# A change to a kernel

A Trainium2 kernel in raw Bass. Each change is traced through the code before it is run; then its result is given, and at the end why.

## The inputs

From the reference program:

~~~python
kernel_name = 'mk_flamingo_gated_d1_seqx_r4_ab3ac4'
~~~

The reference program's inputs, by name, type and shape:

~~~text
x: float32 [4, 512, 512]
ctx_2048: float32 [4, 512, 512]
g_xattn: float32 [1]
g_ffn: float32 [1]
L0_ffn_Wg: float32 [512, 8]
L0_ffn_w1: float32 [8, 512, 2048]
L0_ffn_w2: float32 [8, 2048, 512]
~~~

## The kernel

This version passes the check below. Parts that the changes do not touch are left out, as marked.

~~~python
from contextlib import ExitStack
import concourse.bass as bass
from concourse import mybir
F32 = mybir.dt.float32
F16 = mybir.dt.float16
BF16 = mybir.dt.bfloat16
I32 = mybir.dt.int32
ALU = mybir.AluOpType
ACT = mybir.ActivationFunctionType
X = mybir.AxisListType.X
P = 128
B, T, D = 4, 512, 512
E, F = 8, 2048
S = B * T
C = 640
MT = T // P
NT = S // P
KD = D // P
NF = F // P
NS = C // P
WIDE = 512
FULL = WIDE // P
REST = C - WIDE
PART = 32
# ... lines 25 to 34 left out
GROUPS = ((0, 8), (8, 12), (12, 16))
W1_TILES = (0, 1, 3, 7)
NORMS = ((0, 4), (4, 8), (8, 12), (12, 15), (15, 16))
# ... lines 38 to 40 left out
W_LEAST = 2.0 ** -100
NORM_LEAST = 2.0 ** -60
GATE_SCALE = 2.0 ** 14
# ... lines 44 to 49 stand in the diff
def alone(eng, sem):
    eng.sem_inc(sem, 1)
class Chain:
    def __init__(self, eng, sem, base, steps):
        self.eng, self.sem, self.base, self.steps, self.n = eng, sem, base, steps, 0
    def step(self, ins):
        ins.then_inc(self.sem, 1)
        self.n += 1
        self.eng.wait_ge(self.sem, self.base + self.n)
    def end(self):
        assert self.n == self.steps, (self.n, self.steps)
def build(nc, x, ctx_in, g_xattn, g_ffn, wg, w1, w2, out, xsplit, lists):
    with ExitStack() as stack:
        def sb(name, shape, dt):
            return stack.enter_context(nc.sbuf_tensor(name, shape, dt))
# ... lines 65 to 73 left out
        w1_t = w1.rearrange("e (k p) f -> e p k f", p=P)
# ... lines 75 to 78 left out
        w1_stage = sb("w1_stage", [P, KD, F], F32)
        w2_stage = sb("w2_stage", [P, NF, D], F32)
        w1_split = sb("w1_split", [P, 2, KD, F], F16)
        KB = 256
        region = sb("region", [P, 102 * KB], F32)
        def cut(start_kib, kib, dt=F32):
            piece = region[:, start_kib * KB:(start_kib + kib) * KB]
            return piece if dt == F32 else piece.bitcast(dt)
        w2_split = cut(0, 32, F16).rearrange("p (h f d) -> p h f d", h=2, f=NF)
        hidden = cut(32, 32, F16).rearrange("p (h f c) -> p h f c", h=2, f=NF)
        hidden_rest = cut(64, 8, F16).rearrange("p (h f r c) -> p h f r c", h=2, r=PARTS, f=NF)
        rest_rows = cut(64, 8, F16).rearrange("p (h n) -> p h n", h=2)[:, :, 0:NF * PART]
        xT = cut(72, 10, F16).rearrange("p (j c) -> p j c", j=2 * KD)
        x_slots = cut(82, 10, F16).rearrange("p (s c) -> p s c", s=NS)
# ... lines 93 to 104 left out
        c_most_diag = small[0:JC, 2 * P:2 * P + JC]
        c_most = small[0:JC, 2 * P + JC:2 * P + JC + 1]
        c_deq, c_up, x_deq, x_up = (
# ... lines 108 to 113 stand in the diff
            return piece if dt == F32 else piece.bitcast(dt)
        xqT = [room(8, 8), xqT_odd]
# ... lines 116 to 119 left out
        ident16 = sb("ident16", [P, P], F16)
        before = sb("before", [P, P], F16)
# ... lines 122 to 124 left out
        slot_iota = sb("slot_iota", [P, C], F16)
# ... lines 126 to 142 left out
        std2_b = sb("std2_b", [P, NT], F32)
        rstd_b = sb("rstd_b", [P, NT], F32)
# ... lines 145 to 150 stand in the diff
        marks = sb("marks", [P, NT, 1], F16)
        notes = sb("notes", [P, 2, NT, 2], F32)
# ... lines 153 to 158 left out
        slot_now = sb("slot_now", [P, NT], F32)
        found = sb("found", [P, NS, 3], F32)
        empty = sb("empty", [P, NS], F32)
        row_next = sb("row_next", [P, NS], I32)
        back_next = sb("back_next", [P, NS], I32)
        back_now = sb("back_now", [P, NS], I32)
        unscale_now = sb("unscale_now", [P, 2], F32)
# ... lines 166 to 171 stand in the diff
        spare = sb("spare", [P, 2], F32)
        peak_all = sb("peak_all", [P, 2], F32)
# ... lines 174 to 178 left out
        mm1 = [ps(f"mm1_{i}", [P, 2, 512], F32) for i in range(2)]
        mm2 = [ps(f"mm2_{i}", [P, D], F32) for i in range(2)]
        marks_ps = ps("marks_ps", [P, 512], F32)
        xT_ps = ps("xT_ps", [P, 2 * KD, P], F16)
        def products(f):
            return mm1[0][:, f % 2, :]
# ... lines 185 to 191 left out
        prod = [mm2[0][:, :], mm2[1][:, :]]
        rest_columns = cut(64, 8, F16).rearrange("p (h n) -> p h n", h=2)
        w2_rows = cut(0, 32, F16).rearrange("p (h n) -> p h n", h=2)
        def rest_piece(h, c):
# ... lines 196 to 201 stand in the diff
            return [i0 <= i < i1 for i0, i1 in NORMS].index(True)
        def logits_of(g):
# ... lines 204 to 206 left out
        xT_banks = [xT_ps, mm2[0][:, :].bitcast(F16).rearrange("p (j t) -> p j t", j=2 * KD)]
# ... lines 208 to 211 left out
        place_ps = mm1[0][:, 0, 0:(NT + 1) * E].rearrange("p (i e) -> p i e", i=NT + 1)
# ... lines 213 to 216 left out
        def first_onehot(i):
            if i < FIRST_KEPT:
                return cut(32, 8, F16)[:, i * C:(i + 1) * C]
            return cut(48, 16, F16)[:, (i - FIRST_KEPT) * C:(i - FIRST_KEPT + 1) * C]
        found_ps = marks_ps[:, 0:NS * 3].rearrange("p (s c) -> p s c", s=NS)
        names = """consts_in gains_in w1_in0 w1_in1 w1_in2 w1_in3 w2_in0 w2_in1
        w2_in2 w2_in3 rows_out split_out const_base ident_ready consts tanh_ready prep
        var1 std1_ready centred x_up_ready x_mag_ready x_rounded xT_turned xqT_ready
        ctop ctop_turned ctop_diag ctop_all c_kept c_up_ready c_mag_ready c_rounded
        grammed squared summed sums_read prod_done prod_read mean2 row_squared std2_ready norm_scale xn_ready xn_hi
# ... lines 227 to 233 stand in the diff
        ctx_in_sem = [sem(f"ctx_in{b}") for b in range(B)]
        w1_in = [q[f"w1_in{k}"] for k in range(KD)]
        w2_in = [q[f"w2_in{k}"] for k in range(KD)]
        x_upped = [sem(f"x_upped{b}") for b in range(B)]
        xq_ready = [sem(f"xq_ready{b}") for b in range(B)]
        c_upped = [sem(f"c_upped{b}") for b in range(B)]
        c_ready = [sem(f"c_ready{b}") for b in range(B)]
        split_ready = [sem(f"split_ready{b}") for b in range(B)]
        x_got = [sem(f"x_got{s}") for s in range(NS)]
        acc_got = [sem(f"acc_got{s}") for s in range(NS)]
        xT_in = [sem(f"xT_in{s}") for s in range(NS)]
        rows_back = [sem(f"rows_back{s}") for s in range(NS)]
# ... lines 246 to 249 left out
        def _(sp):
            for b in range(B):
                sp.dma_start(x_all[:, b * MT:(b + 1) * MT, :], x_t[:, b * MT:(b + 1) * MT, :]).then_inc(x_in[b], 16)
                sp.dma_start(ctx[b].rearrange("p (k n) -> p k n", k=KD), ctx_t[b]).then_inc(ctx_in_sem[b], 16)
            def first_w1():
                for k in range(KD):
                    sp.dma_start(w1_stage[:, k, :], w1_t[0, :, k, :]).then_inc(w1_in[k], 16)
            def first_w2():
                for k in range(KD):
                    sp.dma_start(w2_stage[:, WF * k:WF * (k + 1), :],
                                 w2_t[0, :, WF * k:WF * (k + 1), :]).then_inc(w2_in[k], 16)
            def store_split(b, h):
# ... lines 262 to 278 stand in the diff
                for s in range(NS):
                    if s == FULL:
                        sp.wait_ge(q["rest_first"], n)
                        alone(sp, q["sp_passed"])
                        sp.wait_ge(q["rest_more"], n * (PARTS - 1))
                        alone(sp, q["sp_passed"])
                    sp.wait_ge(x_got[s], 16 * n + 16)
                    alone(sp, q["sp_passed"])
                    sp.dma_start_transpose(xT[:, :, s * P:(s + 1) * P], x_slots[:, s, :]).then_inc(xT_in[s], 16)
            def load_w1_part(e, k, after):
                sp.wait_ge(q["w1_lo"], after * KD + k + 1)
                if W1_TILES[k] > 0:
                    alone(sp, q["sp_passed"])
                    sp.wait_ge(q["mm1_done"], after * NF + W1_TILES[k])
                alone(sp, q["sp_passed"])
                sp.dma_start(w1_stage[:, k, :], w1_t[e, :, k, :]).then_inc(w1_in[k], 16)
            def load_w2_part(e, k, after):
                sp.wait_ge(q["w2_lo"], after * NF + WF * (k + 1))
# ... lines 297 to 316 stand in the diff
        @block.gpsimd
        def _(pool):
            for t, v in ((eps4, 4.0 * EPS), (eps_row, 4.0 * D * D * EPS), (unit448, 1.0 / FP8_MAX), (ident32, 0.0), (ones32, 1.0), (ident16, 0.0),
                         (before, 0.0), (ones16, 1.0), (lower_e, 0.0), (spare, 0.0), (zeros, 0.0)):
                last = nc.gpsimd.memset(t[:], v)
            last.then_inc(q["const_base"], 1)
            pool.wait_ge(q["const_base"], 1)
            for t in (ident32, ident16):
                last = nc.gpsimd.affine_select(out=t[:, :], in_=t[:, :], compare_op=ALU.not_equal, fill=1.0, base=0,
                                               pattern=[[-1, P]], channel_multiplier=1)
                if t is ident32:
                    last.then_inc(q["ident_ready"], 1)
            nc.gpsimd.affine_select(out=before[:, :], in_=before[:, :], compare_op=ALU.is_ge, fill=1.0, base=0,
                                    pattern=[[-1, P]], channel_multiplier=1)
            nc.gpsimd.affine_select(out=lower_e[:, :, :], in_=lower_e[:, :, :], compare_op=ALU.is_ge, fill=1.0,
                                    base=0, pattern=[[-1, E], [1, E]], channel_multiplier=0)
# ... lines 333 to 378 left out
            def weight_peak(j, n):
                pool.wait_ge(q[f"peak{j + 1}_in"], n)
                alone(pool, q["pool_passed"])
                nc.gpsimd.partition_all_reduce(peak_all[:, j:j + 1], peak[:, j:j + 1], P,
                                               bass.bass_isa.ReduceOp.max).then_inc(q[f"peak{j + 1}_out"], 1)
            def gather_x(n, first=False):
                pool.wait_ge(q["idx_ready"], n + 1)
                if not first:
# ... lines 387 to 396 stand in the diff
                        acc[:, s, :], None, out_rows,
                        bass.IndirectOffsetOnAxis(ap=row_next[:, s:s + 1], axis=0)).then_inc(acc_got[s], 16)
            def scatter(e, s):
                pool.wait_ge(q["combined"], e * NS + ORDER.index(s) + 2)
                alone(pool, q["pool_passed"])
                pool.indirect_dma_start(
                    out_rows, bass.IndirectOffsetOnAxis(ap=back_now[:, s:s + 1], axis=0), acc[:, s, :], None,
                    bounds_check=S - 1, oob_is_err=False).then_inc(rows_back[s], 16)
# ... lines 405 to 415 stand in the diff
                    need(pool, q["mm1_done"], min(NF, note_after(2 * i + w)))
                    pool.indirect_dma_start(
                        lists, bass.IndirectOffsetOnAxis(ap=goals[:, w, i:i + 1], axis=0), notes[:, w, i, :], None,
                        bounds_check=E * C - 1, oob_is_err=False).then_inc(q["lists_out"], 16)
            pool.wait_ge(q["lists_out"], 16 * 2 * NT)
            pool.dma_start(entries[:, :, :], lists_t[0]).then_inc(q["entries_in"], 16)
            with nc.gpsimd.Fori(0, E - 1) as e:
                weight_peak(0, e + 1)
                pool.wait_ge(q["now_ready"], e * NOW_STEPS + 1)
# ... lines 425 to 439 left out
        def _(pe):
# ... lines 441 to 476 left out
            def router(b, ms=range(MT)):
                for m in ms:
                    i = b * MT + m
                    g = group_of(i)
                    if g == 2:
                        pe.wait_ge(q["xqT_ready"], NT)
                    else:
                        pe.wait_ge(q["c_kept"], B)
                        need(pe, q["logits_read"], min(g, 2))
                    pe.wait_ge(q["xnT_ready"], i + 1)
                    if i == 0:
                        pe.wait_ge(q["consts_in"], 16)
                    bank = mm1[0][:, 1, :] if g >= 2 else spare_ps
                    for k in range(KD):
                        mm = pe.matmul(bank[:, i * E:(i + COPIES) * E], xnT[:, m, k, :],
                                       wg_sb[:, k, :].unsqueeze(1).broadcast_to([P, COPIES, E]),
                                       start=(k == 0), stop=(k == KD - 1), skip_group_check=True)
                    mm.then_inc(q["logits_done"], 1)
            def gram(j, k):
# ... lines 496 to 499 left out
                for c in range(NF):
                    piece = tops[:, c * P:(c + 1) * P]
                    mm = pe.matmul(gram_ps, piece, piece, start=(k == 0 and c == 0), stop=(k == KD - 1 and c == NF - 1),
                                   skip_group_check=True)
                mm.then_inc(q["grammed"], 1)
            def sums(j):
                pe.wait_ge(q["squared"], j + 1)
                pe.matmul(sums_ps, ones32[:, :], squares[:, j:j + 1], start=True, stop=True,
                          skip_group_check=True).then_inc(q["summed"], 1)
            def place(g):
                pe.wait_ge(q["chosen_ready"], g + 1)
                if g == 0:
                    pe.wait_ge(q["xqT_ready"], NT)
                else:
                    pe.wait_ge(q["place_read"], g)
                for j in range(*GROUPS[g]):
                    pe.matmul(place_ps[:, j, :], before[:, :], chosen16[:, j, :], start=(j == 0), stop=False,
                              skip_group_check=True)
                    mm = pe.matmul(place_ps[:, j + 1:NT + 1, :], ones16[:, :],
# ... lines 519 to 540 stand in the diff
            spread_tops(1)
            gram(0, 0)
# ... lines 543 to 589 left out
            attend(3, [3])
            turn_norm(2, [3])
# ... lines 592 to 615 stand in the diff
                        for wh, xh in PASSES:
                            pe.matmul(rest1_flat[:, bass.ds(f * PART, PART)], w1_split[:, wh, k, bass.ds(f * P, P)],
                                      xT[:, xh * KD + k, bass.ds(c * PART + WIDE, PART)],
                                      start=(k == 0 and wh + xh == 0), stop=(k == KD - 1 and wh == 1))
# ... lines 620 to 623 left out
            def first_rows():
                wide = F // PARTS
                for k in range(KD):
                    for wh, xh in PASSES:
                        for g in range(PARTS):
                            mm = pe.matmul(rest1_flat[PART * g:PART * (g + 1), :], xT[:, xh * KD + k, WIDE:WIDE + PART],
# ... lines 630 to 632 left out
            def turn_rows():
                for hh in range(2):
                    for j in range(NF // PARTS):
                        mm = pe.transpose(rest_turns[:, hh, j, :], rest_rows[:, hh, P * j:P * (j + 1)], ident16[:, :])
# ... lines 637 to 667 left out
            def small_rest(e, last):
# ... lines 669 to 673 left out
                for j in range(NF // PARTS):
                    for hh, wh in PASSES:
                        for g in range(PARTS):
                            f = g * (NF // PARTS) + j
                            mm = pe.matmul(rest2[PART * g:PART * (g + 1), :], hidden_rest[:, hh, f, 0, :],
                                           w2_split[:, wh, f, :], start=(j == 0 and hh + wh == 0),
                                           stop=(j == NF // PARTS - 1 and hh == 1))
                mm.then_inc(q["rest2_done"], 1)
            def large_rest(e, last):
# ... lines 683 to 687 left out
                second(e, 1, last, NF // 2, NF)
                pe.wait_ge(q["rest2_read"], e + 1)
                pe.wait_ge(q["rest_lo"], e * PARTS + PARTS + 1)
                second_rest(0, True)
# ... lines 692 to 701 stand in the diff
                            if f == 0 and wh + xh == 0:
# ... lines 703 to 713 stand in the diff
                    no_rest(e, last)
                with pe.Else():
                    some_rest(e, last)
                    with pe.If(load <= WIDE + PART):
                        small_rest(e, last)
                    with pe.Else():
                        large_rest(e, last)
# ... lines 721 to 729 stand in the diff
                return x_all[:, b * MT + m, :]
            def split_w1(n, k):
                act.wait_ge(q["scale1_ready"], n + 1)
                if isinstance(n, int) and k >= 2:
                    act.wait_ge(q["prod_done"], 3 * MT)
                nc.scalar.activation(w1_split[:, 0, k, :], w1_stage[:, k, :], ACT.Copy,
                                     scale=w_scale[:, 0:1]).then_inc(q["w1_hi"], 1)
# ... lines 737 to 742 left out
            def centre(b):
                act.wait_ge(q["var1"], b + 1)
                need(act, q["xT_turned"], (b - 1) * MT)
                for m in range(MT):
                    last = nc.scalar.activation(xq[b % 2][:, m * D:(m + 1) * D], x_tile(b, m), ACT.Identity,
                                                bias=mv[:, b % 2, m, 0:1], scale=-1.0)
                last.then_inc(q["centred"], 1)
            def by_parts(b, ms, scales):
                for j in range(ms[0] * KD, (ms[-1] + 1) * KD):
                    last = nc.scalar.activation(xq[b % 2][:, j * P:(j + 1) * P], xq[b % 2][:, j * P:(j + 1) * P], ACT.Copy,
# ... lines 753 to 809 left out
            def copy_norm(b, ms):
                for m in ms:
                    need(act, q["logits_done"], (b - 1) * MT + m + 1)
                    act.wait_ge(q["xnT_turned"], b * MT + m + 1)
                    nc.scalar.activation(xnT[:, m, :, :], turn_ns[m % 2], ACT.Copy).then_inc(q["xnT_ready"], 1)
            def halve(b, h):
# ... lines 816 to 818 left out
                nc.scalar.activation(xn_split[:, half, 0, :], xn[:, half, :], ACT.Copy).then_inc(q["xn_hi"], 1)
            def keep_logits(g):
                tiles = slice(*GROUPS[g])
                act.wait_ge(q["logits_done"], GROUPS[g][1])
                nc.scalar.activation(logits[:, tiles, :], logits_of(g)[:, tiles, :], ACT.Copy).then_inc(q["logits_read"], 1)
            def exponents():
                act.wait_ge(q["exp_in"], 1)
# ... lines 826 to 833 stand in the diff
            first_root(0)
            centre(0)
# ... lines 836 to 934 left out
            copy_norm(3, [1])
            halve(3, 0)
# ... lines 937 to 955 stand in the diff
                    else:
                        act.wait_ge(q["rest_more"], e * (PARTS - 1) + c)
                    act.wait_ge(q["rest_lo"], e * PARTS + c + 1)
                    nc.scalar.activation(rest_piece(0, c), rest1, ACT.Relu).then_inc(q["rest_hi"], 1)
                    if c == 0:
                        act.wait_ge(q["rest_turned"], e + 1)
                        act.wait_ge(q["rest_lo"], e * PARTS + 2)
                        for hh in range(2):
                            ins = nc.scalar.activation(
                                hidden_rest[:, hh, :, 0, :].rearrange("p (g j) c -> p g j c", g=PARTS),
                                rest_turns[:, hh, :, :].rearrange("p j (g c) -> p g j c", g=PARTS), ACT.Copy)
                        ins.then_inc(q["rest_kept"], 1)
# ... lines 968 to 976 stand in the diff
            dve.sem_inc(q["hidden_done"], 2)
            dve.sem_inc(q["combined"], 1)
# ... lines 979 to 992 left out
            def row_stats(b):
                dve.wait_ge(x_in[b], 16)
                need(dve, q["var1"], b)
                for m in range(MT):
                    last = V.bn_stats(bn[:, m, :], x_tile(b, m))
                prep.step(last)
                need(dve, q["centred"], b - 1)
                for m in range(MT):
                    last = V.bn_aggr(mv[:, b % 2, m, :], bn[:, m, :])
# ... lines 1002 to 1071 left out
            def norm_scale(g):
                tiles = slice(*NORMS[g])
                dve.wait_ge(q["std2_ready"], g + 1)
                dve.wait_ge(q["mean2"], g + 1)
                prep.step(V.reciprocal(std2_b[:, tiles], std_b[:, tiles]))
                prep.step(V.scalar_tensor_tensor(std2_b[:, tiles], row_square[:, tiles], D * EPS, std2_b[:, tiles], ALU.add,
                                                 ALU.mult))
                prep.step(V.scalar_tensor_tensor(std2_b[:, tiles], std_b[:, tiles], 0.25 / D, std2_b[:, tiles], ALU.mult,
                                                 ALU.add))
                prep.step(V.reciprocal(rstd_b[:, tiles], std2_b[:, tiles]))
                V.tensor_tensor(shift[:, tiles], neg_mean[:, tiles], rstd_b[:, tiles], ALU.mult).then_inc(q["norm_scale"], 1)
# ... lines 1083 to 1091 left out
            def first_scale(j):
                u = unit[:, j:j + 1]
                dve.wait_ge(q["summed"], j + 1)
                V.tensor_scalar(u, sums_ps, NORM_LEAST * NORM_LEAST, None, ALU.max).then_inc(q["sums_read"], 1)
                dve.wait_ge(q["sums_read"], j + 1)
                prep.step(V.tensor_scalar(u.bitcast(I32), u.bitcast(I32), 1, None, ALU.logical_shift_right))
                prep.step(V.tensor_scalar(u.bitcast(I32), u.bitcast(I32), float(HALF_BIAS), None, ALU.add))
                prep.step(V.tensor_scalar(u.bitcast(I32), u.bitcast(I32), EXPONENT, None, ALU.bitwise_and))
                V.tensor_scalar(w_unscale[:, j:j + 1], u, 1.0 / NORM_TOP, None, ALU.mult)
                prep.step(V.reciprocal(w_scale[:, j:j + 1], u))
                V.tensor_scalar(w_scale[:, j:j + 1], w_scale[:, j:j + 1], NORM_TOP, None,
                                ALU.mult).then_inc(q[f"scale{j + 1}_ready"], 1)
                dve.wait_ge(q[f"scale{j + 1}_ready"], 1)
# ... lines 1105 to 1135 left out
            def choose(g):
                i0, i1 = GROUPS[g]
                n, tiles = i1 - i0, slice(i0, i1)
                dve.wait_ge(q["logits_read"], g + 1)
                dve.wait_ge(q["xT_turned"], (B - 1) * MT)
                if g == 0:
                    dve.wait_ge(q["consts"], 1)
                logit = logits[:, tiles, :]
                mine, other = over(logit, E), logit.unsqueeze(2).broadcast_to([P, n, E, E])
                lower = lower_e[:, :, :].unsqueeze(1).broadcast_to([P, n, E, E])
                prep.step(V.tensor_tensor(above[:, tiles], other, mine, ALU.subtract))
                prep.step(V.scalar_tensor_tensor(equal[:, tiles], above[:, tiles], 0.0, lower, ALU.is_equal, ALU.mult))
                prep.step(V.scalar_tensor_tensor(above[:, tiles], above[:, tiles], 0.0, equal[:, tiles], ALU.is_gt, ALU.add))
                prep.step(V.tensor_reduce(chosen[:, tiles, :], above[:, tiles], X, ALU.add))
                V.tensor_scalar(chosen16[:, tiles, :], chosen[:, tiles, :], 2.0, None,
                                ALU.is_lt).then_inc(q["chosen_ready"], 1)
                prep.step(V.tensor_scalar(chosen[:, tiles, :], chosen[:, tiles, :], 2.0, None, ALU.is_lt))
            def first_places(g):
                tiles = slice(*GROUPS[g])
# ... lines 1155 to 1175 stand in the diff
            def places():
                dve.wait_ge(q["place_read"], len(GROUPS))
                prep.step(V.scalar_tensor_tensor(chosen[:, :, :], place_ps[:, 0:NT, :], float(C), chosen[:, :, :],
# ... lines 1179 to 1184 stand in the diff
                V.tensor_tensor(prob[:, :, :], logits[:, :, :], over(row_a[:, :], E), ALU.subtract).then_inc(q["exp_in"], 1)
            def gates():
                dve.wait_ge(q["exp_out"], 1)
                prep.step(V.tensor_reduce(row_a[:, :], prob[:, :, :], X, ALU.add))
# ... lines 1189 to 1192 left out
            def notes_of_rows():
# ... lines 1194 to 1196 left out
                for w in range(2):
                    here = here_gates[:, w, :, :]
                    prep.step(V.tensor_tensor(here, codes[:, :, :], over(code_of[:, w, :], E), ALU.is_equal))
                    prep.step(V.tensor_tensor(here, here, prob[:, :, :], ALU.mult))
                    V.tensor_reduce(notes[:, w, :, 1], here, X, ALU.add)
# ... lines 1202 to 1210 stand in the diff
                V.tensor_scalar(empty[:, :], entries[:, :, 0], 0.0, SKIP, ALU.is_equal, ALU.mult)
                ch.step(V.tensor_scalar(row_next[:, :], entries[:, :, 0], -1.0, 0.0, ALU.add, ALU.max))
                V.scalar_tensor_tensor(back_next[:, :], entries[:, :, 0], -1.0, empty[:, :], ALU.add,
                                       ALU.add).then_inc(q["idx_ready"], 1)
# ... lines 1215 to 1287 left out
            choose(0)
            residual(3, [3])
# ... lines 1290 to 1319 stand in the diff
                                           w2_split[:, 0, f, :], ALU.mult, ALU.subtract).then_inc(q["w2_lo"], 1)
                    if not last:
                        ins = peak_w1(n, f)
                        if f == NF - 1:
                            ins.then_inc(q["peaked"], 1)
                            dve.wait_ge(q["peaked"], e * 2 + 1)
                            w_peak(n, 0)
                def combine(s):
                    dve.wait_ge(q["mm2_done"], e * FULL + s + 1)
                    V.scalar_tensor_tensor(acc[:, s, :], mm2[s % 2][:, :], gate_now[:, s:s + 1], acc[:, s, :],
                                           ALU.mult, ALU.add).then_inc(q["combined"], 1)
                def low_rest(c):
                    dve.wait_ge(q["rest_hi"], e * PARTS + c + 1)
                    V.scalar_tensor_tensor(rest_piece(1, c), rest1, 0.0, rest_piece(0, c),
                                           ALU.max, ALU.subtract).then_inc(q["rest_lo"], 1)
# ... lines 1335 to 1372 left out
                if not last:
                    peak_w2(n, 2)
                    peak_w2(n, 3).then_inc(q["peaked"], 1)
                    dve.wait_ge(q["peaked"], e * 2 + 2)
# ... lines 1377 to 1383 left out
                if not last:
                    w_scales(n, 1, e * 2 * SCALE_STEPS + SCALE_STEPS)
# ... lines 1386 to 1392 stand in the diff
def kernel(**inputs):
    import numpy as np
# ... lines 1395 to 1407 left out
~~~

## The check

Each version is built for the chip and then run in the instruction-level simulator with its race detector on. The run must end, and the outputs must be finite and agree with the reference within bounds. A version can fail by a data race, a semaphore race, a deadlock, NaN or inf, wrong values, a read of memory that it has not written, or a refusal by the build. The simulator fills memory that was never written with NaN and refuses most reads of bytes that still belong to an earlier tile.

## Change 1, to the kernel above

~~~diff
--- before.py
+++ after.py
@@ -44,6 +44,8 @@
 SKIP = 4096.0
 FREE_NOTES = 4
 COPIES = 16
+SOON = 3 * MT
+QUADS = F // WIDE
 def need(eng, sem, value):
     if not isinstance(value, int) or value > 0:
         eng.wait_ge(sem, value)
@@ -108,6 +110,9 @@
             small[:, 3 * P + j * B * JC:3 * P + (j + 1) * B * JC].rearrange("p (b j) -> p b j", b=B) for j in range(4))
         x_top = small[:, 5 * P:5 * P + JC]
         c_top = small[:, 6 * P:6 * P + JC]
+        early_xT = cut(0, 2, F16).rearrange("p (j c) -> p j c", j=2 * KD)
+        early_x = cut(2, 2, F16)
+        early_rows = cut(64, 8, F16).rearrange("p (h f) -> p h f", h=2)
         rooms = w1_split[:, :, :, :].rearrange("p h k f -> p (h k f)").bitcast(F32)
         def room(start_kib, kib, dt=F32):
             piece = rooms[:, start_kib * KB:(start_kib + kib) * KB]
@@ -145,6 +150,7 @@
         squares = sb("squares", [P, 2], F32)
         chosen16 = sb("chosen16", [P, NT, E], F16)
         loads = sb("loads", [P, E], I32)
+        lack = sb("lack", [P, 2], F32)
         row_a = sb("row_a", [P, NT], F32)
         codes = sb("codes", [P, NT, E], F32)
         first_code = sb("first_code", [P, E], F32)
@@ -166,6 +172,7 @@
         gate_now = sb("gate_now", [P, NS], F32)
         gate_rest = sb("gate_rest", [P, 2], F32)
         is_small = sb("is_small", [P, E], F32)
+        room_used = sb("room_used", [P, E], F32)
         top1 = sb("top1", [P, NF], F32)
         top2 = sb("top2", [P, KD], F32)
         peak = sb("peak", [P, 2], F32)
@@ -196,6 +203,11 @@
             if c == 0:
                 return rest_rows[:, h, :].rearrange("p (f c) -> p f c", f=NF)
             return hidden_rest[:, h, :, c, :]
+        early_banks = [mm1[1][:, 0, :], mm1[1][:, 1, :], mm2[1][:, :], mm1[1][:, 0, :]]
+        def columns_from(e):
+            return P if isinstance(e, int) and e == 0 else 0
+        def early_piece(j):
+            return j % 2, slice((j // 2) * 2 * KD, (j // 2 + 1) * 2 * KD)
         def group_of(i):
             return [i0 <= i < i1 for i0, i1 in GROUPS].index(True)
         def norm_of(i):
@@ -227,7 +239,7 @@
         xnT_turned xnT_ready logits_done logits_read exp_in exp_out chosen_ready rows_found placed place_read loads_ready listed
         notes_ready zeros_in lists_out entries_in pool_passed dve_passed pe_passed onehot_ready found_done idx_ready
         peak1_in peak1_out peak2_in peak2_out scale1_ready scale2_ready scaling
-        peaked now_ready w1_hi w1_lo w2_hi w2_lo mm1_done hidden_hi hidden_done mm2_done combined
+        peaked now_ready w1_hi w1_lo w2_hi w2_lo mm1_done hidden_hi hidden_done early_onehot early_found early_row early_done early_hi early_lo early_back early_kept split_late mm2_done combined
         turned_slots sp_passed rest_first rest_turned rest_kept rest_more rest_hi rest_lo rest2_done rest2_read rest_sum""".split()
         q = {n: sem(n) for n in names}
         x_in = [sem(f"x_in{b}") for b in range(B)]
@@ -262,17 +274,18 @@
                 sp.wait_ge(split_ready[b], h + 1)
                 half = slice(h * MT // 2, (h + 1) * MT // 2)
                 sp.dma_start(xsplit_t[b][:, half, :], xn_split[:, half, :, :].rearrange("p m h d -> p m (h d)")).then_inc(
-                    q["split_out"], 16)
+                    q["split_late" if b == B - 1 else "split_out"], 16)
             def store_rows(b):
                 sp.wait_ge(q["prod_read"], (b + 1) * MT)
                 sp.dma_start(out_t[b], x_all[:, b * MT:(b + 1) * MT, :]).then_inc(q["rows_out"], 16)
             first_w1()
             sp.wait_ge(q["prod_done"], 2 * MT)
             first_w2()
-            for b in range(B):
+            for b in range(B - 1):
                 store_split(b, 0)
                 store_split(b, 1)
                 store_rows(b)
+            store_rows(B - 1)
             def turn_slots(n):
                 sp.wait_ge(q["mm1_done"], n * NF)
                 alone(sp, q["sp_passed"])
@@ -297,20 +310,27 @@
                 alone(sp, q["sp_passed"])
                 sp.dma_start(w2_stage[:, WF * k:WF * (k + 1), :],
                              w2_t[e, :, WF * k:WF * (k + 1), :]).then_inc(w2_in[k], 16)
+            load_w1_part(1, 0, 0)
+            store_split(B - 1, 0)
+            store_split(B - 1, 1)
             sp.wait_ge(x_got[FULL - 1], 16)
             alone(sp, q["sp_passed"])
-            load_w1_part(1, 0, 0)
+            sp.wait_ge(q["w1_lo"], 2)
+            sp.dma_start(w1_stage[:, 1, :], w1_t[1, :, 1, :]).then_inc(w1_in[1], 16)
             sp.wait_ge(x_got[FULL], 16)
             sp.dma_start_transpose(xT[:, :, FULL * P:NS * P], x_slots[:, FULL, :]).then_inc(xT_in[FULL], 16)
-            def weights(e):
-                load_w1_part(e + 1, 1, e)
+            def weights(e, first=False):
+                if not first:
+                    load_w1_part(e + 1, 1, e)
                 load_w1_part(e + 1, 2, e)
                 load_w2_part(e + 1, 0, e)
                 load_w1_part(e + 1, 3, e)
                 for k in range(1, KD):
                     load_w2_part(e + 1, k, e)
                 turn_slots(e + 1)
-            with nc.sync.Fori(0, E - 2) as e:
+            weights(0, True)
+            load_w1_part(2, 0, 1)
+            with nc.sync.Fori(1, E - 2) as e:
                 weights(e)
                 load_w1_part(e + 2, 0, e + 1)
             weights(E - 2)
@@ -387,10 +407,17 @@
                     for s in range(NS):
                         pool.wait_ge(xT_in[s], 16 * n)
                 alone(pool, q["pool_passed"])
-                for s in range(NS):
+                for s in range(1 if first else 0, NS):
                     pool.indirect_dma_start(
                         x_slots[:, s, :], None, xsplit,
                         bass.IndirectOffsetOnAxis(ap=row_next[:, s:s + 1], axis=0)).then_inc(x_got[s], 16)
+            def gather_early():
+                pool.wait_ge(q["early_row"], 1)
+                pool.wait_ge(q["split_out"], 32 * (B - 1))
+                pool.wait_ge(q["rows_out"], 16 * B)
+                pool.indirect_dma_start(
+                    early_x, None, xsplit[0:SOON * P, :],
+                    bass.IndirectOffsetOnAxis(ap=row_next[:, 0:1], axis=0)).then_inc(x_got[0], 16)
             def gather_acc():
                 for s in range(NS):
                     pool.indirect_dma_start(
@@ -405,11 +432,11 @@
             def note_after(j):
                 return (j - FREE_NOTES) * 4 // 7 + 1
             nc.gpsimd.partition_all_reduce(spare[:, 0:1], spare[:, 1:2], P, bass.bass_isa.ReduceOp.max)
-            pool.wait_ge(q["split_out"], 32 * B)
+            gather_early()
+            pool.wait_ge(q["split_late"], 32)
             gather_x(0, first=True)
             pool.wait_ge(q["zeros_in"], 16)
             pool.wait_ge(q["notes_ready"], 1)
-            pool.wait_ge(q["rows_out"], 16 * B)
             gather_acc()
             for i in range(NT):
                 for w in range(2):
@@ -519,22 +546,58 @@
                                    chosen16[:, j:j + 1, :].broadcast_to([P, NT - j, E]), start=False,
                                    stop=(j == NT - 1), skip_group_check=True)
                 mm.then_inc(q["placed"], 1)
+            def find_early():
+                for i in range(SOON):
+                    pe.wait_ge(q["early_onehot"], i + 1)
+                    if i == 0:
+                        pe.wait_ge(q["sums_read"], 2)
+                    mm = pe.matmul(found_ps[:, 0, 0:1], first_onehot(i)[:, 0:P], marks[:, i, 0:1],
+                                   start=(i == 0), stop=(i == SOON - 1), skip_group_check=True)
+                mm.then_inc(q["early_found"], 1)
             def find_rows(i0, i1):
+                pe.wait_ge(q["early_row"], 1)
                 for i in range(i0, i1):
                     pe.wait_ge(q["onehot_ready"], i + 1)
-                    if i == 0:
-                        pe.wait_ge(q["sums_read"], 2)
-                    for s in range(NS):
+                    for s in range(1, NS):
                         mm = pe.matmul(found_ps[:, s, 0:1], first_onehot(i)[:, s * P:(s + 1) * P], marks[:, i, 0:1],
-                                       start=(i == 0 and s == 0), stop=(i == NT - 1), skip_group_check=True)
+                                       start=False, stop=(i == NT - 1), skip_group_check=True)
                     mm.then_inc(q["found_done"], 1)
             def turn_slots(s, into):
                 pe.wait_ge(x_got[s], 16)
                 if s >= 2:
                     pe.wait_ge(xT_in[s - 2], 16)
+                rows = early_x if s == 0 else x_slots[:, s, :]
                 for j in range(2 * KD):
-                    mm = pe.transpose(into[:, j, :], x_slots[:, s, j * P:(j + 1) * P], ident16[:, :])
+                    mm = pe.transpose(into[:, j, :], rows[:, j * P:(j + 1) * P], ident16[:, :])
                 mm.then_inc(q["turned_slots"], 1)
+            def early_product(n, ks):
+                if 0 in ks:
+                    if n == 0:
+                        pe.wait_ge(xT_in[0], 16)
+                        pe.wait_ge(q["prod_read"], NT)
+                        pe.wait_ge(q["w1_hi"], KD)
+                        pe.wait_ge(q["w1_lo"], KD)
+                    if n == QUADS - 1:
+                        pe.wait_ge(q["early_lo"], 1)
+                for k in ks:
+                    for wh, xh in ((0, 0), (0, 1), (1, 0)):
+                        mm = pe.matmul(early_banks[n], early_xT[:, xh * KD + k, :],
+                                       w1_split[:, wh, k, n * WIDE:(n + 1) * WIDE],
+                                       start=(k == 0 and wh + xh == 0), stop=(k == KD - 1 and wh == 1),
+                                       skip_group_check=True)
+                if KD - 1 in ks:
+                    mm.then_inc(q["early_done"], 1)
+            def turn_early(j):
+                h, fs = early_piece(j)
+                if j < 2:
+                    pe.wait_ge(xT_in[FULL - 2 + j], 16)
+                    pe.wait_ge(q["early_lo"], QUADS)
+                else:
+                    pe.wait_ge(q["early_kept"], j - 1)
+                for t in range(2 * KD):
+                    f = fs.start + t
+                    mm = pe.transpose(xT_banks[j % 2][:, t, :], early_rows[:, h, f * P:(f + 1) * P], ident16[:, :])
+                mm.then_inc(q["early_back"], 1)
             turn_tops(0)
             spread_tops(0)
             turn_tops(1)
@@ -592,24 +655,30 @@
             router(2, [0, 1])
             place(0)
             sums(1)
-            router(2, [2])
+            router(2, [2, 3])
             turn_norm(3, [0])
-            router(2, [3])
             turn_norm(3, [1])
             router(3, [0])
+            place(1)
             turn_norm(3, [2])
             router(3, [1])
-            place(1)
             turn_norm(3, [3])
+            find_early()
             router(3, [2, 3])
-            find_rows(0, 7)
+            find_rows(0, SOON)
+            turn_slots(0, xT_banks[0])
+            early_product(0, (0, 1))
             place(2)
-            find_rows(7, 16)
-            turn_slots(0, xT_banks[0])
+            early_product(0, (2, 3))
+            find_rows(SOON, NT)
+            early_product(1, range(KD))
             turn_slots(1, xT_banks[1])
             turn_slots(2, xT_banks[0])
+            early_product(2, range(KD))
             turn_slots(3, xT_banks[1])
+            early_product(3, range(KD))
             PASSES = ((0, 0), (0, 1), (1, 0))
+            EARLY_TURNS = (2, 3, 5, 6)
             def first_rest(c):
                 with nc.tensor.Fori(0, NF) as f:
                     for k in range(KD):
@@ -692,10 +761,13 @@
                 with nc.tensor.Fori(1, NF) as f:
                     second_rest(f, False)
                 end_loop("rest2_done")
-            def expert(e, last):
+            def first(e):
+                at = columns_from(e)
                 for s in range(FULL):
                     pe.wait_ge(xT_in[s], 16 * e + 16)
                 for f in range(NF):
+                    if at > 0 and f in EARLY_TURNS:
+                        turn_early(EARLY_TURNS.index(f))
                     pe.wait_ge(q["hidden_done"], e * NF + f + 1)
                     for k in range(KD):
                         for wh, xh in PASSES:
@@ -703,11 +775,12 @@
                                 pe.wait_ge(q["w1_hi"], e * KD + k + 1)
                             if f == 0 and wh == 1:
                                 pe.wait_ge(q["w1_lo"], e * KD + k + 1)
-                            mm = pe.matmul(products(f), w1_split[:, wh, k, f * P:(f + 1) * P], xT[:, xh * KD + k, 0:WIDE],
+                            mm = pe.matmul(products(f)[:, at:WIDE], w1_split[:, wh, k, f * P:(f + 1) * P],
+                                           xT[:, xh * KD + k, at:WIDE],
                                            start=(k == 0 and wh + xh == 0), stop=(k == KD - 1 and wh == 1))
                     mm.then_inc(q["mm1_done"], 1)
-                    if f == 1:
-                        load = pe.value_load(loads[0:1, bass.ds(e, 1)], min_val=0, max_val=S)
+            def rest_of(e, last):
+                load = pe.value_load(loads[0:1, bass.ds(e, 1)], min_val=0, max_val=S)
                 second(e, 0, last)
                 pe.wait_ge(xT_in[FULL], 16 * e + 16)
                 with pe.If(load <= WIDE):
@@ -721,9 +794,12 @@
                 second(e, 2, last)
                 second(e, 3, last)
             pe.wait_ge(q["loads_ready"], 1)
+            first(0)
+            pe.wait_ge(q["early_kept"], QUADS)
             with nc.tensor.Fori(0, E - 1) as e:
-                expert(e, False)
-            expert(E - 1, True)
+                rest_of(e, False)
+                first(e + 1)
+            rest_of(E - 1, True)
         @block.scalar
         def _(act):
             def x_tile(b, m):
@@ -826,8 +902,18 @@
                 nc.scalar.activation(prob[:, :, :], prob[:, :, :], ACT.Exp).then_inc(q["exp_out"], 1)
             def first_columns(s):
                 act.wait_ge(q["turned_slots"], s + 1)
-                nc.scalar.activation(xT[:, :, s * P:(s + 1) * P], xT_banks[s % 2][:, :, :],
-                                     ACT.Copy).then_inc(xT_in[s], 16)
+                if s == 0:
+                    act.wait_ge(q["rows_out"], 16 * B)
+                columns = early_xT if s == 0 else xT[:, :, s * P:(s + 1) * P]
+                nc.scalar.activation(columns, xT_banks[s % 2][:, :, :], ACT.Copy).then_inc(xT_in[s], 16)
+            def early_high(n):
+                act.wait_ge(q["early_done"], n + 1)
+                nc.scalar.activation(early_rows[:, 0, n * WIDE:(n + 1) * WIDE], early_banks[n],
+                                     ACT.Relu).then_inc(q["early_hi"], 1)
+            def keep_early(j):
+                h, fs = early_piece(j)
+                act.wait_ge(q["early_back"], j + 1)
+                nc.scalar.activation(hidden[:, h, fs, 0:P], xT_banks[j % 2][:, :, :], ACT.Copy).then_inc(q["early_kept"], 1)
             act.dma_start(gains[:, 0:1], g_xattn.unsqueeze(0).broadcast_to([P, 1])).then_inc(q["gains_in"], 16)
             act.dma_start(gains[:, 1:2], g_ffn.unsqueeze(0).broadcast_to([P, 1])).then_inc(q["gains_in"], 16)
             gain()
@@ -937,19 +1023,28 @@
             copy_norm(3, [2, 3])
             halve(3, 1)
             keep_logits(2)
+            first_columns(0)
             exponents()
-            first_columns(0)
+            early_high(0)
             first_columns(1)
+            early_high(1)
             first_columns(2)
             first_columns(3)
-            def expert(e, last):
+            early_high(2)
+            early_high(3)
+            def first_half(e):
+                at = columns_from(e)
                 for f in range(NF):
                     act.wait_ge(q["mm1_done"], e * NF + f + 1)
-                    nc.scalar.activation(hidden[:, 0, f, 0:WIDE], products(f), ACT.Relu).then_inc(q["hidden_hi"], 1)
+                    nc.scalar.activation(hidden[:, 0, f, at:WIDE], products(f)[:, at:WIDE],
+                                         ACT.Relu).then_inc(q["hidden_hi"], 1)
                     if f == 0:
                         act.wait_ge(q["scale2_ready"], e + 1)
                     nc.scalar.activation(w2_split[:, 0, f, :], w2_stage[:, f, :], ACT.Copy,
                                          scale=w_scale[:, 1:2]).then_inc(q["w2_hi"], 1)
+                    if at > 0 and f + 1 in EARLY_KEPT:
+                        keep_early(EARLY_KEPT.index(f + 1))
+            def second_half(e, last):
                 for c in range(PARTS):
                     if c == 0:
                         act.wait_ge(q["rest_first"], e + 1)
@@ -968,9 +1063,12 @@
                 if not last:
                     for s in range(KD):
                         split_w1(e + 1, s)
+            EARLY_KEPT = (3, 4, 6, 7)
+            first_half(0)
             with nc.scalar.Fori(0, E - 1) as e:
-                expert(e, False)
-            expert(E - 1, True)
+                second_half(e, False)
+                first_half(e + 1)
+            second_half(E - 1, True)
         @block.vector
         def _(dve):
             V = nc.vector
@@ -1155,21 +1253,34 @@
                 dve.wait_ge(q["placed"], g + 1)
                 prep.step(V.scalar_tensor_tensor(slot_now[:, tiles], place_ps[:, tiles, 0], float(C), chosen[:, tiles, 0],
                                                  ALU.is_lt, ALU.mult))
-                V.scalar_tensor_tensor(slot_now[:, tiles], place_ps[:, tiles, 0], 1.0, slot_now[:, tiles], ALU.add,
+                if g == 1:
+                    prep.step(V.tensor_scalar(lack[:, 0:1], place_ps[:, NT, 0:1], -1.0, float(P), ALU.mult, ALU.add))
+                    prep.step(V.tensor_scalar(lack[:, 0:1], lack[:, 0:1], 0.0, None, ALU.max))
+                    prep.step(V.tensor_scalar(lack[:, 1:2], lack[:, 0:1], 1.0, None, ALU.add))
+                base = lack[:, 1:2] if g == 2 else 1.0
+                V.scalar_tensor_tensor(slot_now[:, tiles], place_ps[:, tiles, 0], base, slot_now[:, tiles], ALU.add,
                                        ALU.mult).then_inc(q["place_read"], 1)
                 dve.wait_ge(q["place_read"], g + 1)
-            def first_onehots(i0, i1):
+            def early_onehots(i0, i1):
                 for i in range(i0, i1):
                     if i == 0:
                         dve.wait_ge(q["consts"], 1)
                         dve.wait_ge(q["xT_turned"], NT)
                     elif i == FIRST_KEPT:
                         dve.wait_ge(q["prod_done"], NT)
-                    V.tensor_scalar(first_onehot(i), slot_iota[:, :], slot_now[:, i:i + 1], None,
+                    V.tensor_scalar(first_onehot(i)[:, 0:P], slot_iota[:, 0:P], slot_now[:, i:i + 1], None,
+                                    ALU.is_equal).then_inc(q["early_onehot"], 1)
+            def first_onehots(i0, i1):
+                for i in range(i0, i1):
+                    V.tensor_scalar(first_onehot(i)[:, P:C], slot_iota[:, P:C], slot_now[:, i:i + 1], None,
                                     ALU.is_equal).then_inc(q["onehot_ready"], 1)
+            def early_row():
+                dve.wait_ge(q["early_found"], 1)
+                V.tensor_scalar(row_next[:, 0:1], found_ps[:, 0, 0:1], -1.0, 0.0, ALU.add, ALU.max).then_inc(q["early_row"], 1)
             def first_rows():
                 dve.wait_ge(q["found_done"], NT)
-                V.tensor_scalar(row_next[:, :], found_ps[:, :, 0], -1.0, 0.0, ALU.add, ALU.max).then_inc(q["idx_ready"], 1)
+                V.tensor_scalar(row_next[:, 1:NS], found_ps[:, 1:NS, 0], -1.0, 0.0, ALU.add,
+                                ALU.max).then_inc(q["idx_ready"], 1)
                 prep.step(V.tensor_scalar(empty[:, :], found_ps[:, :, 0], 0.0, SKIP, ALU.is_equal, ALU.mult))
                 V.scalar_tensor_tensor(back_next[:, :], found_ps[:, :, 0], -1.0, empty[:, :], ALU.add,
                                        ALU.add).then_inc(q["rows_found"], 1)
@@ -1179,6 +1290,7 @@
                                                  ALU.is_lt, ALU.mult))
                 prep.step(V.scalar_tensor_tensor(codes[:, :, :], place_ps[:, 0:NT, :], 1.0,
                                                  first_code[:, :].unsqueeze(1).broadcast_to([P, NT, E]), ALU.add, ALU.add))
+                prep.step(V.tensor_scalar(codes[:, SOON:NT, 0], codes[:, SOON:NT, 0], lack[:, 0:1], None, ALU.add))
                 prep.step(V.tensor_tensor(codes[:, :, :], codes[:, :, :], chosen[:, :, :], ALU.mult))
             def powers():
                 prep.step(V.tensor_reduce(row_a[:, :], logits[:, :, :], X, ALU.max))
@@ -1202,9 +1314,16 @@
                 prep.step(V.tensor_scalar(unused[:, :, :], code_of[:, :, :], 0.0, 2 * SKIP, ALU.is_equal, ALU.mult))
                 V.scalar_tensor_tensor(goals[:, :, :], code_of[:, :, :], -1.0, unused[:, :, :], ALU.add,
                                        ALU.add).then_inc(q["notes_ready"], 1)
+            def early_low(n):
+                dve.wait_ge(q["early_hi"], n + 1)
+                rows = slice(n * WIDE, (n + 1) * WIDE)
+                V.scalar_tensor_tensor(early_rows[:, 1, rows], early_banks[n], 0.0, early_rows[:, 0, rows],
+                                       ALU.max, ALU.subtract).then_inc(q["early_lo"], 1)
             def list_loads():
-                V.tensor_scalar(is_small[:, :], place_ps[:, NT, :], float(WIDE + PART), None, ALU.is_le)
-                V.tensor_copy(loads[:, :], place_ps[:, NT, :]).then_inc(q["loads_ready"], 1)
+                V.tensor_copy(room_used[:, :], place_ps[:, NT, :])
+                prep.step(V.tensor_scalar(room_used[:, 0:1], place_ps[:, NT, 0:1], lack[:, 0:1], None, ALU.add))
+                V.tensor_scalar(is_small[:, :], room_used[:, :], float(WIDE + PART), None, ALU.is_le)
+                V.tensor_copy(loads[:, :], room_used[:, :]).then_inc(q["loads_ready"], 1)
             def read_list(n):
                 ch = Chain(dve, q["listed"], (n - 1) * FIND_STEPS, FIND_STEPS)
                 dve.wait_ge(q["entries_in"], 16 * n + 16)
@@ -1290,30 +1409,37 @@
             norm_mean(4)
             first_places(0)
             norm_scale(3)
+            norm_scale(4)
+            choose(1)
+            early_onehots(0, 8)
+            first_scale(1)
+            first_places(1)
+            early_onehots(8, SOON)
             first_onehots(0, 2)
-            norm_scale(4)
-            first_scale(1)
-            first_onehots(2, 6)
-            choose(1)
+            early_row()
             low_rows(3, 0)
-            first_onehots(6, 7)
-            first_places(1)
-            first_onehots(7, 12)
+            first_onehots(2, 8)
             low_rows(3, 1)
             choose(2)
+            first_onehots(8, SOON)
+            first_places(2)
+            first_onehots(SOON, NT)
             powers()
-            first_places(2)
-            first_onehots(12, 16)
             first_rows()
             places()
             list_loads()
             gates()
+            early_low(0)
+            early_low(1)
             notes_of_rows()
+            early_low(2)
+            early_low(3)
             def expert(e, last):
                 n = e + 1
+                at = columns_from(e)
                 for f in range(NF):
                     dve.wait_ge(q["hidden_hi"], e * NF + f + 1)
-                    V.scalar_tensor_tensor(hidden[:, 1, f, 0:WIDE], products(f), 0.0, hidden[:, 0, f, 0:WIDE],
+                    V.scalar_tensor_tensor(hidden[:, 1, f, at:WIDE], products(f)[:, at:WIDE], 0.0, hidden[:, 0, f, at:WIDE],
                                            ALU.max, ALU.subtract).then_inc(q["hidden_done"], 1)
                     dve.wait_ge(q["w2_hi"], e * NF + f + 1)
                     V.scalar_tensor_tensor(w2_split[:, 1, f, :], w2_stage[:, f, :], w_scale[:, 1:2],
@@ -1386,7 +1512,8 @@
                     low_w1(n, 2)
                     low_w1(n, 3)
                 combine(3)
-            with nc.vector.Fori(0, E - 1) as e:
+            expert(0, False)
+            with nc.vector.Fori(1, E - 1) as e:
                 expert(e, False)
             expert(E - 1, True)
 _INS = ["x", "ctx_2048", "g_xattn", "g_ffn", "L0_ffn_Wg", "L0_ffn_w1", "L0_ffn_w2"]
~~~

### Trace

1. Hunks in order.
   - Constants SOON=12 and QUADS=4.
   - Views early_xT (region 0-2 KiB), early_x (2-4 KiB) and early_rows (64-72 KiB); new tensors lack and room_used.
   - early_banks, columns_from and early_piece; nine semaphores.
   - SP: the last batch's split stores count on split_late; w1 loads are reordered; the weights loop is peeled.
   - Pool: gather_early, and gather_x starts at slot 1.
   - PE: find_early, early_product, turn_early; a reordered prologue; expert is split into first and rest_of and rotated.
   - ACT: first_columns(0) goes to early_xT and before exponents; early_high and keep_early; rotated loop.
   - DVE: the lack arithmetic, split onehots, early_row, early_low, a new prologue order, and expert(0) peeled.

2. Sizes. early_xT is 8·128 fp16 = 2 KiB. early_x is 1024 fp16 = 2 KiB. early_rows is 2·2048 fp16 = 8 KiB. New SBUF is 8 + 32 bytes per partition. The printed semaphore names and lists stay below the 256 on the core, of which some are reserved.

3. Does found_ps accumulate correctly? find_early uses `start=(i == 0)` on column 0 only, over tiles 0..11. The first matmul clears the bank's bits. find_rows uses `start=False` on s=1..4, in columns 3, 6, 9 and 12: the first write finds clear bits and overwrites, later ones add, as the Trainium skill's PSUM page states. Column 0 keeps its data. DVE reads it in early_row, and PE waits `early_row, 1` before touching that bank again, so there is no collision.

4. Can a row of tiles 12..15 belong in slots 0..127? lack = max(0, 128 − place_ps[:, NT, 0]) is taken after place(1), when that column counts tiles 0..11. `base = lack[:, 1:2] if g == 2` moves later rows past 128. codes receives the same lack for tiles 12..15, and room_used receives it for the load. The added place_ps reads precede the place_read increment that place(2) waits for, so the PE write follows them.

5. Onehot bytes. early_onehots writes 0:128 and first_onehots 128:640. Tiles 12..15 have only the second part, and find_rows reads only s ≥ 1. Tiles 0..7 use slot_now from first_places(0); tiles 8..11 come after first_places(1). The region waits for i=0 and FIRST_KEPT now precede every first_onehots on the same queue.

6. Prologue cycle? choose(1) needs logits_read 2, which needs logits_done 12; `router(2, [2, 3])` gives that before place(1). keep_logits(1) is not in the printed ACT tail from `copy_norm(3, [1])`, which shows only keep_logits(2), so it lies earlier. norm_scale(4) precedes find_early, so turn_norm(3,[3]) can run. early_row then waits early_found 1, and no printed input of find_early needs low_rows(3,0).

7. Second half of the prologue. gather_early waits split_out 96 (six stores) and rows_out 64 (four). Both are full totals, so a partial DMA count cannot satisfy them. The source view is rows 0..1535, while split_late stores write batch 3, rows 1536 up: disjoint. PE turns slot 0; ACT stores early_xT after keep_logits(2); early_product(0,(0,1)) runs; place(2) then lets DVE reach powers, so exponents, placed after first_columns(0), ends. early_high(0) follows; early_low(0) raises early_lo to 1, which early_product(3) needs. early_low(2) waits for early_hi 3, which follows turned slots 1..3. Those need x gathers, issued before the notes_ready wait; slots 2 and 3 also need ACT's `first_columns(0)` and `first_columns(1)`. No cycle.

8. Banks. early_product uses mm1[1] banks 0 and 1, mm2[1], then mm1[1] bank 0 again after early_lo 1. The n=0 wait on xT_in[0] also orders after keep_logits(2) and all copy_norm; prod_read NT covers mm2[1]. turn_slots uses xT_ps and mm2[0], which are separate. In turn_early, j=0 and j=1 wait xT_in[2] and xT_in[3], and j=2 and j=3 wait early_kept 1 and 2. ACT supplies those after f=2 and f=3, before PE's f=5 and f=6. second(0) follows early_kept 4.

9. SBUF reuse. Region 0-4 KiB becomes w2_split f=0..3. ACT writes it only after mm1_done 1, which follows early_product(3), matmuls completing in order. Both writers into 0-4 KiB wait rows_out 64. rest_rows is reused after rest_first, behind early_kept 4. xT columns 0:128 are unwritten for expert 0, but first(0) reads 128:512 and the rest reads from 512.

10. What held 64-72 KiB earlier? The declarations are left out. early_high(0) follows exp_in, hence low_rows(3,1) and every onehot, so engine readers are covered. If xn_split lay there, its DMA would be ordered only by split_late, which early_high(0) does not follow. The printed lines do not place it there, and the old gather's split_out wait would also fit x_slots or xT.

11. list_loads: room_used is copied without a wait, then column 0 is rewritten with a step. Is that a race? The second instruction reads place_ps and lack, not room_used, so only two writes of one strict-FIFO engine meet. read_list already takes a later DVE increment as covering the earlier unsignalled write of empty. The is_small read follows the waited step.

12. Rotated loops. PE runs first(0), [rest_of(e), first(e+1)] for e=0..6, then rest_of(7); mm1_done reaches 16(e+1) as before. ACT has the same rotation. early_piece gives h0 f0-7, h1 f0-7, h0 f8-15, h1 f8-15; with columns 128:512 from the normal path, hidden is fully written. DVE expert(0) passes integers to helpers that are partly left out. The unseen Chain declaration for prep gains five steps; no end() call on it is printed.

13. SP: `w1_lo, 2` releases w1_stage k=1 once both splits have read it. The dropped mm1_done wait guarded no stage byte in the printed lines. load_w1_part(2,0,1) keeps its place after weights(0).

14. The riskiest new access is early_rows at 64-72 KiB, closed for engine readers by exp_in; the hidden placement and prep's length leave some doubt. No fault follows from printed lines, so the forecast is a pass.

Verdict before the run: it passes the check (chance of passing: 73 in 100).

### Result

The version failed with a data race.

~~~text
RaceCondition: Single-core race (core 0)
WRITE(room_used) without proper synchronization with prior op WRITE(room_used) which is DVE instruction #252, but this WRITE is only synchronized with DVE instructions through #251.
Prior Instruction I-4467 : DVE TensorCopy wait:S[prep]>=107 out=[dt.float32@room_used_set:[[8, 128], [1, 8]]] in=[dt.float32@mm1_0_set+128:[[1024, 128], [1, 8]]] 
Current Instruction I-4468 : DVE TensorScalarPtr out=[dt.float32@room_used_set:[[8, 128], [1, 1]]] in=[dt.float32@mm1_0_set+128:[[1024, 128], [1, 1]], dt.float32@lack_set:[[2, 128], [1, 1]]] op0=AluOpType.add reverse0=False op1=AluOpType.bypass reverse1=False apply_transpose=False is_tensor_scalar_addr=False is_scalar_tensor_tensor=False is_tensor_tensor_scan=False negate_second_output=False  update:S[prep]++1
~~~

## Trying a fix

Step 11 named this pair and wrongly took queue order as enough. I-4467, DVE #252, writes all eight columns of `room_used` without an increment; I-4468 rewrites column 0, synchronized only through #251. The copy needs its own increment and wait, before the rewrite.

~~~diff
--- before.py
+++ after.py
@@ -1321,5 +1321,5 @@
                                        ALU.max, ALU.subtract).then_inc(q["early_lo"], 1)
             def list_loads():
-                V.tensor_copy(room_used[:, :], place_ps[:, NT, :])
+                prep.step(V.tensor_copy(room_used[:, :], place_ps[:, NT, :]))
                 prep.step(V.tensor_scalar(room_used[:, 0:1], place_ps[:, NT, 0:1], lack[:, 0:1], None, ALU.add))
                 V.tensor_scalar(is_small[:, :], room_used[:, :], float(WIDE + PART), None, ALU.is_le)
~~~

The copy now increments prep and DVE waits for that count before column 0 is rewritten; the rewrite's own step still covers both later readers. Values stay the same. The one new risk in the patch is a longer prep chain, but the failing version already reached simulation with five added steps. Accesses later in the prologue and in the peeled first expert may still hide a race, notably early_rows at 64 to 72 KiB. Chance of passing: 77 in 100.

The patched version passed the check.

The passing run confirms that the step between the two writes ends the race and that no fault the check finds stood behind it, the doubt about 64 to 72 KiB included; it was not run on a chip. The patch cures the fault by adding the missing order. It keeps every part of the change.

## Why change 1 failed

The deciding rule comes from the message: two overlapping DVE writes need a completion wait or an explicit drain between them, and queue order is neither. Before the change `list_loads` had no such pair: it wrote `is_small` and `loads` once each, both straight from `place_ps`, so nothing there needed a wait between two writes.

The run does not show whether a chip would be harmed. The Vector page says that a next op that is not held may start before the earlier one ends, and it reports measured stale same-engine reads after writes; this pair is two writes, and it was not run on a chip.

The trace in hindsight. Step 11 asked the right question, "Is that a race?", and answered it with "only two writes of one strict-FIFO engine meet". Strict FIFO is issue order; the Vector page says the DRAIN does not fence data and denies that same-engine order makes a dependent read safe. The supporting precedent, `empty` in `read_list`, is a different case: a later instruction's increment is waited for before `empty` is read, so that wait stands between the two accesses. Here the increment and wait came with the second write itself. The added `lack` lines in `first_places` showed the change's own convention: each write of `lack[:, 0:1]`, the first included, goes through `prep.step`, while the copy into `room_used` did not. Step 14's "No fault follows from printed lines" was therefore false as well: both writes are printed, with no wait between them.

Step 11's next remark stands: the `is_small` read comes after the waited step, which covers both writes. Step 10 left a doubt about 64-72 KiB; the patched version leaves those lines unchanged, and the check accepted them.

To carry over. When a change makes DVE write the same bytes twice, such as a whole tile and then part of it, look for a wait or an explicit drain between the two writes that covers the completion of the first; a wait for the second write's own increment comes too late.
